# A change to a kernel

A Trainium2 kernel in raw Bass. Each change is traced through the code before it is run; then its result is given, and at the end why.

## The inputs

From the reference program:

~~~python
kernel_name = 'mk_perceiver_d2_seqx_r8_ce5e40'
~~~

The reference program's inputs, by name, type and shape:

~~~text
x: float32 [8, 64, 256]
ctx_2048: float32 [8, 128, 256]
L0_xattn_Wq: float32 [256, 256]
L0_xattn_bq: float32 [256]
L0_xattn_Wkv: float32 [256, 512]
L0_xattn_bkv: float32 [512]
L0_xattn_Wp: float32 [256, 256]
L0_xattn_bp: float32 [256]
L0_attn_Wq: float32 [256, 2048]
L0_attn_Wk: float32 [256, 2048]
L0_attn_Wv: float32 [256, 2048]
L0_attn_Wo: float32 [2048, 256]
L0_attn_lambda_init: float32 [16]
L0_ffn_w_gate: float32 [256, 8]
L0_ffn_w_gate_up: float32 [8, 256, 256]
L0_ffn_w_down: float32 [8, 128, 256]
L0_ffn_w_sh_gate_up: float32 [256, 1024]
L0_ffn_w_sh_down: float32 [512, 256]
L1_xattn_q_w: float32 [256, 2048]
L1_xattn_q_b: float32 [2048]
L1_xattn_k_w: float32 [256, 2048]
L1_xattn_k_b: float32 [2048]
L1_xattn_v_w: float32 [256, 2048]
L1_xattn_v_b: float32 [2048]
L1_xattn_ki_w: float32 [256, 2048]
L1_xattn_ki_b: float32 [2048]
L1_xattn_vi_w: float32 [256, 2048]
L1_xattn_vi_b: float32 [2048]
L1_xattn_o_w: float32 [2048, 256]
L1_xattn_o_b: float32 [256]
L1_xattn_nq_s: float32 [2048]
L1_xattn_nkt_s: float32 [2048]
L1_xattn_nki_s: float32 [2048]
L1_attn_W_latent: float32 [256, 128]
L1_attn_b_latent: float32 [128]
L1_attn_W_d: float32 [256, 2048]
L1_attn_b_d: float32 [2048]
L1_attn_W_proj: float32 [2048, 256]
L1_attn_b_proj: float32 [256]
L1_ffn_Wg: float32 [8, 256]
L1_ffn_w1: float32 [8, 704, 256]
L1_ffn_w3: float32 [8, 704, 256]
L1_ffn_w2: float32 [8, 256, 704]
~~~

## The kernel

This version passes the check below. Parts that the changes do not touch are left out, as marked.

~~~python
from contextlib import ExitStack
import numpy as np
import concourse.bass as bass
from concourse import mybir
ALU = mybir.AluOpType
ACT = mybir.ActivationFunctionType
AX = mybir.AxisListType
F32 = mybir.dt.float32
F32R = mybir.dt.float32r
BF16 = mybir.dt.bfloat16
I16 = mybir.dt.int16
I32 = mybir.dt.int32
U32 = mybir.dt.uint32
P = 128
D = 256
C2 = D // P
B, T = 8, 64
NT = B * T // P
NTOK = B * T
S = 128
NKT = B
# ... lines 22 to 25 left out
E0, E1 = 8, 8
CH0 = 12
CH1 = 11
CHUNKS = 6
# ... lines 30 to 35 stand in the diff
SENT = -3.0e38
WA, WB = 768, 512
L0A = (0, 16, 512, 256)
VG = 4
# ... lines 40 to 53 left out
    def up(self):
        self.n += 1
        return self.base + self.n
def build(nc, x_in, ctx_in, w_x0, w_l0a, w_l0f, w_l1p, w_l1x, w_l1a, w_l1f, gates, vecs, rows, ident_in, mask_in, rope_in, rotm_in, wl_in, out):
    with ExitStack() as top:
        def sem(name):
            return top.enter_context(nc.semaphore(name))
        def sb(name, shape, dt=F32, ctx=top):
            return ctx.enter_context(nc.sbuf_tensor(name, shape, dt))
        ps = top.enter_context(nc.psum_tensor("ps", [P, 8, 512], F32))
        x = sb("x", [P, NT, D])
        xn = sb("xn", [P, NT, D])
# ... lines 66 to 72 left out
        ident = sb("ident", [P, P])
# ... lines 74 to 82 left out
        gate = sb("gate", [P, 2, C2, 8])
# ... lines 84 to 86 left out
        xg = sb("xg", [P, GATHERS, D], ctx=mw)
        xgt = sb("xgt", [P, 2, C2, P], ctx=mw)
        act_g = sb("act_g", [P, 2, WIDE], ctx=mw)
        hx = sb("hx", [P, WIDE], ctx=mw)
        hx_hi = sb("hx_hi", [P, 2, WIDE], F32R, mw)
        hx_lo = sb("hx_lo", [P, 2, WIDE], F32R, mw)
        og = sb("og", [P, 2, D], ctx=mw)
        place_j = sb("place_j", [P, 8, P], F32R, mw)
# ... lines 95 to 100 left out
        ctx = sb("ctx", [P, NKT, D])
        below = sb("below", [P, P], BF16)
        ones_bf = sb("ones_bf", [P, P], BF16)
        before = sb("before", [P, NT, 8], BF16)
        count_j = sb("count_j", [P, P], I32)
# ... lines 106 to 139 left out
        x0 = {n: sem("x0_" + n) for n in (
            "wx_hi", "filled", "mm", "ke", "ve", "dve", "q2", "vr", "vq", "qrep", "kint", "kd", "k1", "kres", "k2", "krep", "idbf", "vti", "vi_t", "vi", "pta",
            "turn", "qkt", "s", "nm", "nb", "e", "pt", "pv", "rs", "out", "y", "at_t", "at_hi", "at_lo")}
# ... lines 143 to 145 left out
        ff = {n: sem("ff_" + n) for n in ("lg", "dve", "shift", "e", "comb", "gates", "g", "sg", "h", "hhi", "hlo", "ev")}
        l1 = {n: sem("l1_" + n) for n in ("set", "sqq", "kst", "qst", "sqk", "acck", "accq", "accp", "ms", "var", "placed", "s", "se", "dve", "sh", "e", "p", "t", "te", "u", "uhi", "ulo", "ohi", "olo")}
        la = {n: sem("la_" + n) for n in ("wl", "tab", "kd", "km", "lt", "lte", "dve", "q", "qm", "qe", "s", "sh", "e", "p", "t", "te", "pv", "ohi", "olo")}
        again = {
# ... lines 150 to 156 stand in the diff
        gather_landed = [sem("gather_landed_%d" % r) for r in range(GATHERS)]
        added = sem("added")
        sums_set, xn_stored, WV = wv_hi, wv_lo, H // VG
        def mo_at(name, n):
            return again[name][1] + n
# ... lines 162 to 176 left out
        def token_halves(pe, n):
            if n is None:
                return [slice(0, NTOK)]
            return first_halves(pe, n)
        def first_halves(pe, n):
            for k in range(2):
                pe.wait_ge(ln_lo, 2 * n + k - 1)
                yield slice(k * NTOK // 2, (k + 1) * NTOK // 2)
        def apart(eng):
            eng.sem_inc(passed, 1)
        def load_block(sp, n, k, m, src, stage, skip=0, first=False):
# ... lines 188 to 198 left out
        def load_first(sp, src, stage, skip=0):
# ... lines 200 to 309 left out
        def ln_dve_split(dve, n, base=0):
            for j in range(2):
                bank, hi, lo = ln_views(j, base)
                dve.wait_ge(ln_hi, 2 * n + j + 1)
                nc.vector.tensor_tensor(lo, bank, hi.bitcast(F32), ALU.subtract).then_inc(ln_lo, 1)
# ... lines 315 to 322 left out
        def busy(pe, bank, count):
            for _ in range(count):
                nc.tensor.matmul(ps[:, bank, :], ident_bf[:], ident_bf[:].unsqueeze(1).broadcast_to([P, 4, P]), start=True, stop=True)
# ... lines 326 to 337 left out
        def ln_act(act, n, base=0):
            for j in range(2):
                bank, hi, _ = ln_views(j, base)
                act.wait_ge(ln_t, 2 * n + j + 1)
                nc.scalar.activation(hi, bank, ACT.Copy).then_inc(ln_hi, 1)
# ... lines 343 to 366 left out
        def flat(ap):
            return ap.rearrange("p a b -> p (a b)")
# ... lines 369 to 378 left out
        pt = sb("pt", [P, RING, B * S], BF16, m0)
# ... lines 380 to 389 left out
        vi = sb("vi", [P, NKT, D], BF16, m0)
        qkt = sb("qkt", [P, 2, NTOK + B * S], BF16, m0)
        ei = flat(kres[:]).bitcast(I16).rearrange("p (r n) -> p r n", r=RING)
        vf = acc[:].rearrange("p (c n) -> p c n", c=C2)
        nm = sb("nm", [P, 3], ctx=m0)
        nb = sb("nb", [P, 3], ctx=m0)
# ... lines 396 to 419 left out
        h_hi = sb("h_hi", [P, 2, 512], F32R, m2)
        h_lo = sb("h_lo", [P, 2, 512], F32R, m2)
# ... lines 422 to 427 left out
        sq = flat(soft[:])
        rk = flat(xn[:, 2:4, :]).rearrange("p (g k) -> p g k", g=4)
# ... lines 430 to 440 left out
        dtl = sb("dtl", [P, NT, P], ctx=m4)
        m4.close()
        mc.close()
# ... lines 444 to 451 stand in the diff
        chosen = sb("chosen", [P, NT, 8], BF16, m5)
        chosen4 = sb("chosen4", [P, NT, 8, 4], BF16, m5)
        shift = sb("shift", [P, NT, 8], ctx=m5)
        over = sb("over", [32, P], BF16, m5)
        slot1 = sb("slot1", [P, NT, 8], ctx=m5)
        own = sb("own", [P, 3, NT], ctx=m5)
        own_i = sb("own_i", [P, 2 * NT], I32, m5)
        own_tile = sb("own_tile", [P, 2 * NT], I32, m5)
        own_row = sb("own_row", [P, 2 * NT], I32, m5)
        in_tile = sb("in_tile", [P, 2 * NT, SLOTS], ctx=m5)
        token_v = sb("token_v", [P, 2 * NT, SLOTS], F32R, m5)
        tile_at = sb("tile_at", [P, SLOTS], ctx=m5)
        begun = sb("begun", [P, SLOTS, 8], ctx=m5)
        begun_sum = sb("begun_sum", [P, SLOTS], ctx=m5)
        expert_of = sb("expert_of", [P, SLOTS], I32, m5)
        gather_idx = sb("gather_idx", [P, SLOTS], U32, m5)
        scatter_idx = sb("scatter_idx", [P, SLOTS], U32, m5)
        unused = sb("unused", [P, SLOTS], ctx=m5)
        second = sb("second", [P, NT, 8], ctx=m5)
        own_w = sb("own_w", [P, 2, NT], ctx=m5)
        own_w_hi = sb("own_w_hi", [P, 2 * NT], F32R, m5)
        own_w_lo = sb("own_w_lo", [P, 2 * NT], F32R, m5)
        weight_v = sb("weight_v", [P, 2 * NT, 2 * SLOTS], F32R, m5)
        slot_w = sb("slot_w", [P, SLOTS], ctx=m5)
# ... lines 476 to 482 stand in the diff
        sums_d = nc.dram_tensor("sums_d", (NTOK + P, D), F32)
        mu = ExitStack()
        ptx = sb("ptx", [P, 2, 4, 2, 2 * T], ctx=mu)
# ... lines 486 to 488 left out
        def setup_sync(sp):
            sp.dma_start(row[:], rows).then_inc(row_loaded, 16)
            sp.dma_start(x[:, 0:2, :], x_in[:, 0:2, :]).then_inc(x_loaded[0], 16)
            sp.dma_start(ident[:], ident_in).then_inc(ident_loaded, 16)
# ... lines 493 to 500 left out
            for dst, src in ((vec, vecs), (mask, mask_in), (rope, rope_in), (gate, gates), (rotm, rotm_in), (wl, wl_in)):
# ... lines 502 to 507 left out
        def setup_pool(pool):
# ... lines 509 to 514 left out
            nc.gpsimd.tensor_tensor(row_lo, row[:, 0:2 * D], row_hi.bitcast(F32), ALU.subtract).then_inc(row_lo_done, 1)
# ... lines 516 to 521 left out
        row_hi, row_lo, row_one = wa_hi[0:1, 0, 0:2 * D], wa_lo[0:1, 0, 0:2 * D], wa_hi[0:1, 1, 0:P]
# ... lines 523 to 527 left out
        def l0x_pe_before(pe):
            def context(h):
                pe.wait_ge(ctx_loaded[h], 16)
                for c in range(C2):
                    for k in range(4):
                        last = nc.tensor.transpose(ps[:, CT_BANK[h] + c, k * P:(k + 1) * P], ctx[:, 4 * h + k, c * P:(c + 1) * P], ident[:])
# ... lines 534 to 593 left out
        def l0x_turn_values(pe, c):
            pe.wait_ge(x0["vti"], 2 * (c + 1))
            pe.wait_ge(x0["qkt"], (3, 6)[c])
            for k in range(NKT):
                last = nc.tensor.transpose(bank_bf(1)[:, k * P:(k + 1) * P], vti[:, c, k * P:(k + 1) * P], ident_bf[:])
            last.then_inc(x0["vi_t"], 1)
# ... lines 600 to 602 left out
        def l0x_turn(pe, pair, part):
            if pair and part:
                pe.wait_ge(x0["qkt"], 2 * pair + part)
            if pair == 1:
                pe.wait_ge(x0["qkt"], 2)
            if (pair, part) in ((1, 1), (3, 0)):
                pe.wait_ge(x0["vi"], pair // 2 + 1)
# ... lines 610 to 613 left out
            last.then_inc(x0["turn"], 1)
# ... lines 615 to 620 left out
        def l0x_pe_unit(pe, n):
            k, a, t, pair, u = n % 8, (n % 8) // 4, n % 4, n // 8, (n // 8) % 2
            if n < UNITS:
                if k == 0 and n:
                    pe.wait_ge(x0["qkt"], 2 * pair + 2)
# ... lines 626 to 629 left out
                for j in range(2):
                    if n == 0:
                        pe.wait_ge(x0["qkt"], j + 1)
# ... lines 633 to 635 left out
            if n >= VL:
# ... lines 637 to 639 left out
                if kp == 0 and q % 4 == 0:
                    pe.wait_ge(x0["vi"], q // 4 + 1)
                if n - VL in ACT_CASTS:
                    pe.wait_ge(x0["pta"], ACT_CASTS.index(n - VL) + 1)
                else:
                    pe.wait_ge(x0["pt"], n - VL + 1 - sum(m < n - VL for m in ACT_CASTS))
# ... lines 646 to 655 left out
        def l0x_out(pe, c, tiles):
            pe.wait_ge(x0["at_lo"], c + 1)
# ... lines 658 to 661 left out
        def l0x_pe(pe):
            l0x_pe_before(pe)
            for n in range(UNITS + VL):
# ... lines 665 to 667 left out
                if n == UNITS:
                    pe.wait_ge(x0["qkt"], H)
# ... lines 670 to 688 left out
        def wx_low(pool, k, n):
            pool.wait_ge(x0["wx_hi"], n)
            cols = slice(k * D, (k + 1) * D)
            nc.gpsimd.tensor_tensor(wx_lo[:, :, cols], wx[:, :, cols], wx_hi[:, :, cols].bitcast(F32), ALU.subtract).then_inc(wx_split, 1)
        def l0x_pool_units(pool):
            def unit(n):
# ... lines 695 to 698 left out
                nc.gpsimd.tensor_copy(pt[:, r, :], pti[:, r, :]).then_inc(x0["pt"], 1)
            def bias(n):
                col, b = 2 * (n // 8) + (n % 4) * H + n % 8 // 4, n % 3
                pool.wait_ge(x0["nm"], n + 1)
                if n >= 3:
                    pool.wait_ge(x0["e"], n - 2)
                nc.gpsimd.tensor_scalar(nb[:, b:b + 1], nm[:, b:b + 1], qs[:, col:col + 1], LN255, ALU.mult, ALU.add).then_inc(x0["nb"], 1)
            def value_ints(c, j):
                pool.wait_ge(x0["vq"], c + 1)
                nc.gpsimd.tensor_tensor(vti[:, c, j * 512:(j + 1) * 512], vf[:, c, j * 512:(j + 1) * 512], rnd[:, :].broadcast_to([P, 512]), ALU.subtract).then_inc(x0["vti"], 1)
            for n in range(UNITS + CAST):
# ... lines 710 to 715 left out
                if n == 5:
                    pool.wait_ge(row_hi_done, 4)
                    nc.gpsimd.tensor_tensor(out_lo, row[:, R_BP:R_BP + D], out_hi.bitcast(F32), ALU.subtract).then_inc(row_lo_done, 1)
# ... lines 719 to 722 left out
        def l0x_sync(sp):
            for n in range(UNITS):
                r = n % RING
                sp.wait_ge(x0["e"], n + 1)
                if n >= RING:
                    sp.wait_ge(x0["pt"], n - RING + 1)
                sp.dma_start_transpose(pti[:, r, :].rearrange("p (k q) -> p k q", q=P), ei[:, r, :]).then_inc(turned_in[r], 16)
        def l0x_act(act):
            act.wait_ge(row_loaded, 16)
            act.wait_ge(set_up, 1)
            nc.scalar.activation(row_one, ones[0:1, :], ACT.Copy).then_inc(row_hi_done, 1)
            nc.scalar.activation(row_hi, row[:, 0:2 * D], ACT.Copy).then_inc(row_hi_done, 1)
            act.wait_ge(wk_loaded, 16)
            nc.scalar.activation(wx_hi[:, :, D:2 * D], wx[:, :, D:2 * D], ACT.Copy).then_inc(x0["wx_hi"], 1)
            def weights_hi(k):
                nc.scalar.activation(wx_hi[:, :, k * D:(k + 1) * D], wx[:, :, k * D:(k + 1) * D], ACT.Copy).then_inc(x0["wx_hi"], 1)
            for h in range(2):
                act.wait_ge(ct_t, h + 1)
                nc.scalar.activation(ct_hi[:, :, 512 * h:512 * (h + 1)], ps[:, CT_BANK[h]:CT_BANK[h] + 2, :], ACT.Copy).then_inc(ct_hi_done, 1)
            act.wait_ge(wx_loaded, 16)
            weights_hi(2)
            for j in range(2):
                bank = ln_views(j, CT_BANK[0])[0]
                act.wait_ge(ln_t, j + 1)
                nc.scalar.activation(xt_full[:, :, 2 * j * P:2 * (j + 1) * P].rearrange("p c (t n) -> p t c n", n=P), bank, ACT.Copy).then_inc(ln_hi, 1)
            weights_hi(3)
            nc.scalar.activation(out_one, ones[0:1, :], ACT.Copy).then_inc(row_hi_done, 1)
            nc.scalar.activation(out_hi, row[:, R_BP:R_BP + D], ACT.Copy).then_inc(row_hi_done, 1)
# ... lines 751 to 755 left out
            def values(c):
                act.wait_ge(x0["mm"], 4 + c)
                nc.scalar.activation(vf[:, c, :], flat(ps[:, V_BANK[c]:V_BANK[c] + 2, :]), ACT.Identity, bias=vec[:, XVB + c:XVB + c + 1]).then_inc(x0["ve"], 1)
            def key_part(r, j):
                ready, src, done = (x0["kd"], kf, x0["k1"]) if r == 0 else (x0["kres"], kres, x0["k2"])
                act.wait_ge(ready, j + 1)
                nc.scalar.activation(slot_of(k_rep, r, 4 * j), head_bits(src, 4 * j), ACT.Copy).then_inc(done, 1)
# ... lines 763 to 768 left out
            for r in range(1, 3):
                nc.scalar.activation(slot_of(q_rep, r, 0), slot_of(q_rep, 0, 0), ACT.Copy).then_inc(x0["qrep"], 1)
            key_part(1, 0)
            key_part(1, 1)
            for part in range(2):
                cols = slice(PART * P * part, min(PART * P * (part + 1), NTOK + B * S))
                act.wait_ge(x0["turn"], part + 1)
# ... lines 776 to 779 left out
            def unit(n):
# ... lines 781 to 787 left out
                nc.scalar.activation(ei[:, n % RING, :], slot(n), ACT.Exp, bias=nb[:, n % 3:n % 3 + 1],
                                     scale=qs[:, col:col + 1], accum_out=sums[:, u, k:k + 1]).then_inc(x0["e"], 1)
# ... lines 790 to 882 left out
                nc.vector.tensor_copy(qkt[:, pair % 2, cols], turn_bank(pair, part)[:, 0:cols.stop - cols.start]).then_inc(x0["qkt"], 1)
# ... lines 884 to 897 left out
                    nc.vector.tensor_reduce(nm[:, n % 3:n % 3 + 1], slot(n), AX.X, ALU.max, negate=True).then_inc(x0["nm"], 1)
# ... lines 899 to 904 left out
                nc.vector.scalar_tensor_tensor(xt_lo[:, c, :], ps[:, 1 + c, :], vs[:, c:c + 1], xt_hi[:, c, :].bitcast(F32), ALU.mult, ALU.subtract).then_inc(x0["at_lo"], 1)
# ... lines 906 to 914 left out
                    nc.vector.tensor_copy(vi[:, :, k * P:(k + 1) * P], bank_bf(1).rearrange("p (k d) -> p k d", d=P)).then_inc(x0["vi"], 1)
# ... lines 916 to 1190 left out
        def ffn_down(m, u, bank, r0, r1, first, final, closing=False):
# ... lines 1192 to 1231 left out
        def l0f_pe(pe):
            ln_pe(pe, 2, 4, idle=(2, 10, 2, 2))
            pe.wait_ge(ff["gates"], 2)
            def down(m, u):
# ... lines 1236 to 1573 left out
        def l1x_dve(dve):
# ... lines 1575 to 1588 left out
                nc.vector.tensor_copy(per_p[:, 0:1], idx_p[:, 0:1]).then_inc(mo["table"], 1)
                dve.wait_ge(mo["table"], mo_at("table", 1))
                nc.vector.tensor_scalar(idx_p[:, 1:2], idx_p[:, 0:1], 3, None, ALU.bitwise_and).then_inc(mo["table"], 1)
                dve.wait_ge(mo["table"], mo_at("table", 2))
                nc.vector.tensor_scalar(per_p[:, 1:2], idx_p[:, 1:2], float(P), 0.5, ALU.mult, ALU.add).then_inc(mo["table"], 1)
                nc.vector.tensor_scalar(per_p[:, 3:4], idx_p[:, 1:2], 0.0, None, ALU.is_equal).then_inc(mo["table"], 1)
                dve.wait_ge(mo["table"], mo_at("table", 4))
                nc.vector.tensor_tensor(per_p[:, 1:2], per_p[:, 1:2], per_p[:, 3:4], ALU.subtract).then_inc(mo["table"], 1)
                nc.vector.tensor_scalar(per_p[:, 2:3], per_p[:, 0:1], float(NTOK + 1), None, ALU.add).then_inc(mo["table"], 1)
                nc.vector.tensor_scalar(per_p[:, 4:5], per_p[:, 0:1], float(P // 2), None, ALU.is_ge).then_inc(mo["table"], 1)
                nc.vector.tensor_scalar(per_p[:, 5:6], per_p[:, 0:1], float(P // 2), None, ALU.is_lt).then_inc(mo["table"], 1)
                nc.vector.tensor_scalar(below[:], count_j[:], per_p[:, 0:1], None, ALU.is_ge).then_inc(mo["table"], 1)
                nc.vector.tensor_scalar(before[:], count_j[:, 0:32].rearrange("p (e k) -> p e k", k=4)[:, :, 0].unsqueeze(1).broadcast_to([P, NT, 8]), per_p[:, 0:1], float(P), ALU.is_gt, ALU.mult).then_inc(mo["table"], 1)
# ... lines 1602 to 1634 left out
            def scaled(m, u):
                nc.vector.tensor_tensor(mx[:, 4 * u:4 * u + 4], mx[:, 4 * u:4 * u + 4], rms[:, NKT:NKT + NT], ALU.mult).then_inc(l1["sh"], 1)
            def weights(m, u):
# ... lines 1638 to 1642 left out
            def mixed(pair, c):
                dve.wait_ge(l1["uhi"], 2 * pair + c + 1)
                nc.vector.tensor_tensor(by_pair(u_lo, c), mixed_in_bank(), by_pair(u_hi, c).bitcast(F32), ALU.subtract).then_inc(l1["ulo"], 1)
            def outs(h, u):
                dve.wait_ge(l1["ohi"], h + 1)
                nc.vector.scalar_tensor_tensor(ot_lo[:, u, 0, :], ps[:, VALUE_BANK[u], :], vec[:, bass.ds(h + VB, 1)], ot_hi[:, u, 0, :].bitcast(F32), ALU.add, ALU.subtract).then_inc(l1["olo"], 1)
# ... lines 1649 to 1679 left out
            nc.vector.tensor_tensor(rk, rk, rms[:, NKT:NKT + NT].unsqueeze(2).broadcast_to([P, NT, S]), ALU.mult).then_inc(l1["placed"], 1)
            dve.wait_ge(l1["placed"], 2)
# ... lines 1682 to 1807 left out
        def l1a_act(act):
# ... lines 1809 to 1813 left out
            def table(k, n):
# ... lines 1815 to 1822 left out
            nc.scalar.activation(parts[:], ps[:, 2, 2 * T:2 * T + H + 2], ACT.Copy).then_inc(la["tab"], 1)
# ... lines 1824 to 1827 left out
            nc.scalar.activation(lat[:].rearrange("p t d -> p (t d)"), ps[:, 3, :], ACT.Copy).then_inc(la["lte"], 1)
            def turned(j):
                act.wait_ge(la["t"], j + 1)
                nc.scalar.activation(flat(dtl[:]), ps[:, 2, :], ACT.Copy).then_inc(la["te"], 1)
# ... lines 1832 to 1860 left out
        def l1a_dve(dve):
# ... lines 1862 to 1864 left out
            def keys():
# ... lines 1866 to 1870 left out
                nc.vector.tensor_tensor(flat(krot[:]), flat(krot[:]), flat(kodd[:]), ALU.add).then_inc(la["km"], 1)
# ... lines 1872 to 1874 left out
            def rotated(j):
                dve.wait_ge(la["qm"], 2 * j + 2)
                nc.vector.tensor_tensor(flat(qrot[:]), flat(qrot[:]), flat(qodd[:]), ALU.add).then_inc(la["qe"], 1)
            def outs(j, u):
                dve.wait_ge(la["ohi"], j + 1)
                for a in range(2):
                    last = nc.vector.tensor_tensor(by_batch(ot_lo[:, u, a, :]), banks45f(a),
                                                   by_batch(ot_hi[:, u, a, :]).bitcast(F32), ALU.subtract)
                last.then_inc(la["olo"], 1)
            def shifted(j):
                c = Count(count_of(j))
                dve.wait_ge(la["s"], j + 1)
                if j not in MASK_PE:
                    nc.vector.tensor_tensor(groups(st), groups(ps[:, 3, :]), mask[:].unsqueeze(1).broadcast_to([P, 8, T]), ALU.add).then_inc(la["dve"], 1)
                    dve.wait_ge(la["dve"], c.up())
                nc.vector.tensor_reduce(mx[:], groups(masked_of(j)), AX.X, ALU.max, negate=True).then_inc(la["dve"], 1)
                dve.wait_ge(la["dve"], c.up())
                nc.vector.tensor_scalar(mx[:], mx[:], HD ** -0.5, None, ALU.mult).then_inc(la["sh"], 1)
            def weights(j, u):
# ... lines 1894 to 1902 left out
            for j in range(STEPS):
# ... lines 1904 to 1909 left out
                weights(j, j % 2)
# ... lines 1911 to 1916 left out
        def slot_of_tile(m):
            return (m - 1) % RAWS
        def tiles_sync(sp):
            def load_tile(r, slot, first):
                sp.dma_start(tw[:, slot, :, :], w_l1f[bass.ds(first, CHUNKS)].rearrange("k p m -> p k m")).then_inc(tile_loaded[r], 16)
# ... lines 1922 to 1926 left out
            for k in range(2):
                sp.wait_ge(ln_xn, 2 * 5 + k + 1)
                sp.dma_start(xn_d[k * 2 * P:(k + 1) * 2 * P].rearrange("(t p) d -> p t d", p=P), xn[:, 2 * k:2 * k + 2, :]).then_inc(xn_stored, 16)
            sp.wait_ge(mo["expert"], mo_at("expert", 1))
            for m in range(1, TILES):
                r = m % RAWS
                e = sp.value_load(expert_of[0:1, m:m + 1], min_val=0, max_val=E1 - 1)
                if m >= RAWS:
                    sp.wait_ge(mo["up"], mo_at("up", m - RAWS + 1))
                    sp.wait_ge(mo["dw_lo"], mo_at("dw_lo", m - RAWS + 1))
                pair = e // 2
# ... lines 1938 to 1944 stand in the diff
                sp.dma_start(out[:, 2 * k:2 * k + 2, :], x[:, 2 * k:2 * k + 2, :]).then_inc(stored, 16)
            sp.wait_ge(stored, 32)
        def up_banks(m):
            return 3 * (m % 2)
        def up_gate(m, g):
            return flat(ps[:, up_banks(m):up_banks(m) + 3, :])[:, g * WIDE:(g + 1) * WIDE]
        def l1f_pe(pe):
            ln_pe(pe, 5, 4, idle=(2, 10, 2, 2))
            for k in range(2):
                pe.wait_ge(ln_hi, 2 * 5 + k + 1)
                for t in half(k):
                    for c in range(C2):
                        last = nc.tensor.matmul(ps[:, 6, 8 * t:8 * t + 8], xt_full[:, c, t * P:(t + 1) * P], gate[:, 1, c, :], start=c == 0, stop=c == 1)
            last.then_inc(mo["logits"], 1)
            busy(pe, 2, 8)
            pe.wait_ge(mo["chosen"], mo_at("chosen", 1))
            pe.wait_ge(mo["table"], mo_at("table", 10))
            ranks = ps[:, 7, 0:8 * NT].rearrange("p (t e) -> p t e", t=NT)
            nc.tensor.matmul(ranks, below[:], chosen[:], start=True, stop=False, skip_group_check=True)
            for t in range(1, NT):
                nc.tensor.matmul(ranks[:, t:NT, :], ones_bf[:], chosen[:, 0:NT - t, :], start=False, stop=False, skip_group_check=True)
            pe.wait_ge(mo["chosen"], mo_at("chosen", 2))
            for t in range(NT):
                last = nc.tensor.matmul(ps[0:32, 6, 0:P], chosen4[:, t, :, :].rearrange("p e k -> p (e k)"), ones_bf[:], start=t == 0, stop=t == NT - 1)
            last.then_inc(mo["counts"], 1)
            pe.wait_ge(mo["over"], mo_at("over", 1))
# ... lines 1971 to 1993 stand in the diff
                pe.wait_ge(mo["x_copied"], mo_at("x_copied", m + 1))
                pe.wait_ge(tile_loaded[r], TURNED + 16 * (m // RAWS + 1))
                if m >= 2:
                    pe.wait_ge(mo["h"], mo_at("h", m - 1))
                for g in range(2):
# ... lines 1999 to 2004 stand in the diff
                pe.wait_ge(mo["dw_lo"], mo_at("dw_lo", m + 1))
                pe.wait_ge(mo["h_lo"], mo_at("h_lo", m + 1))
                if m:
                    pe.wait_ge(mo["scaled"], mo_at("scaled", m))
                for k in range(CHUNKS):
# ... lines 2010 to 2034 stand in the diff
                pool.wait_ge(mo["scaled"], mo_at("scaled", m + 1))
                if m:
                    pool.wait_ge(added, 16 * m)
                else:
                    pool.wait_ge(sums_set, WV + 32)
                nc.gpsimd.indirect_dma_start(sums_d[:, :], bass.IndirectOffsetOnAxis(scatter_idx[:, m:m + 1], 0), og[:, m % 2, :], None, compute_op=ALU.add).then_inc(added, 16)
# ... lines 2041 to 2050 stand in the diff
                    gather(m + 3)
        def l1f_act(act):
            def x_copy(m):
# ... lines 2054 to 2064 stand in the diff
                nc.scalar.activation(act_g[:, m % 2, P:WIDE - P], up_gate(m, 0)[:, P:WIDE - P], ACT.Silu).then_inc(mo["gate"], 1)
            def h_high(m):
                act.wait_ge(mo["h"], mo_at("h", m + 1))
                if m >= 2:
                    act.wait_ge(mo["down"], mo_at("down", m - 1))
                nc.scalar.activation(hx_hi[:, m % 2, :], hx[:], ACT.Copy).then_inc(mo["h_hi"], 1)
            def down_high(m):
                r, u = m % RAWS, m % 2
                act.wait_ge(tile_loaded[r], TURNED + 16 * (m // RAWS + 1))
                if m >= 2:
                    act.wait_ge(mo["down"], mo_at("down", m - 1))
                nc.scalar.activation(dw_hi[:, u, :, :], tw[:, slot_of_tile(m), :, 4 * P:6 * P], ACT.Copy).then_inc(mo["dw_hi"], 1)
            load_table(act, ACT.Silu)
            down_high(0)
            for j in range(2):
                act.wait_ge(ln_t, 2 * 5 + j + 1)
                nc.scalar.activation(xt_full[:, :, 2 * j * P:2 * (j + 1) * P].rearrange("p c (t n) -> p t c n", n=P), ln_views(j, 4)[0], ACT.Copy).then_inc(ln_hi, 1)
            act.wait_ge(mo["shift"], mo_at("shift", 1))
            nc.scalar.activation(shift[:], shift[:], ACT.Tanh).then_inc(mo["tanh"], 1)
            x_copy(0)
            act.wait_ge(mo["masks"], mo_at("masks", 2))
            for m in range(TILES):
# ... lines 2087 to 2095 stand in the diff
            nc.vector.memset(logit[:, :, 8:16], SENT)
            dve.wait_ge(mo["table"], mo_at("table", 10))
            nc.vector.tensor_scalar(tile_at[:], count_j[:, 0:SLOTS], float(P), None, ALU.mult).then_inc(mo["table"], 1)
            ln_dve_norm(dve, 5)
# ... lines 2100 to 2106 left out
            nc.vector.tensor_tensor(shift[:], best[:, :, 0:1].broadcast_to([P, NT, 8]), best[:, :, 1:2].broadcast_to([P, NT, 8]), ALU.add).then_inc(step, 1)
# ... lines 2108 to 2116 left out
            nc.vector.tensor_copy(chosen4[:].rearrange("p t e k -> p (t e) k"), chosen[:].rearrange("p t e -> p (t e)").unsqueeze(2).broadcast_to([P, NT * 8, 4])).then_inc(mo["chosen"], 1)
# ... lines 2118 to 2120 left out
            dve.wait_ge(mo["ranks"], mo_at("ranks", 1))
            nc.vector.tensor_tensor(slot1[:], ps[:, 7, 0:8 * NT].rearrange("p (t e) -> p t e", t=NT), chosen[:], ALU.mult).then_inc(step, 1)
            dve.wait_ge(step, c.up())
            nc.vector.tensor_reduce(own[:, 1, :], slot1[:], AX.X, ALU.max).then_inc(step, 1)
            nc.vector.tensor_reduce(own[:, 2, :], slot1[:], AX.X, ALU.add).then_inc(step, 1)
            c.up()
            dve.wait_ge(step, c.up())
            nc.vector.tensor_tensor(own[:, 0, :], own[:, 2, :], own[:, 1, :], ALU.subtract).then_inc(step, 1)
# ... lines 2129 to 2134 stand in the diff
            dve.wait_ge(step, c.up())
            def places(k):
                cols = slice(4 * k, 4 * k + 4)
                nc.vector.tensor_tensor(place_j[:, cols, :], count_j[:].unsqueeze(1).broadcast_to([P, 4, P]), own_row[:, cols].unsqueeze(2).broadcast_to([P, 4, P]), ALU.is_equal).then_inc(mo["place"], 1)
            places(0)
            nc.vector.tensor_tensor(in_tile[:], count_j[:, 0:SLOTS].unsqueeze(1).broadcast_to([P, 8, SLOTS]), own_tile[:].unsqueeze(2).broadcast_to([P, 8, SLOTS]), ALU.is_equal).then_inc(step, 1)
# ... lines 2141 to 2153 stand in the diff
            dve.wait_ge(step, c.up())
            nc.vector.scalar_tensor_tensor(scatter_idx[:], unused[:], -1.0, ps[:, 6, 0:SLOTS], ALU.add, ALU.add).then_inc(mo["scatter_at"], 1)
            dve.wait_ge(mo["tanh"], mo_at("tanh", 1))
            nc.vector.tensor_scalar(shift[:], shift[:], 1.0, 0.5, ALU.add, ALU.mult).then_inc(step, 1)
            dve.wait_ge(step, c.up())
            nc.vector.tensor_tensor(shift[:], shift[:], chosen[:], ALU.mult).then_inc(step, 1)
            nc.vector.tensor_tensor(second[:], slot1[:], own[:, 1, :].unsqueeze(2).broadcast_to([P, NT, 8]), ALU.is_equal).then_inc(step, 1)
# ... lines 2161 to 2164 left out
            nc.vector.tensor_reduce(own_w[:, 1, :], second[:], AX.X, ALU.add).then_inc(step, 1)
            nc.vector.tensor_tensor(shift[:], shift[:], second[:], ALU.subtract).then_inc(step, 1)
            c.up()
            dve.wait_ge(step, c.up())
            nc.vector.tensor_reduce(own_w[:, 0, :], shift[:], AX.X, ALU.add).then_inc(step, 1)
            dve.wait_ge(step, c.up())
            nc.vector.tensor_copy(own_w_hi[:], flat(own_w[:])).then_inc(step, 1)
            dve.wait_ge(step, c.up())
            nc.vector.tensor_tensor(own_w_lo[:], flat(own_w[:]), own_w_hi[:].bitcast(F32), ALU.subtract).then_inc(step, 1)
            dve.wait_ge(step, c.up())
            for part, cols in ((own_w_hi, slice(0, SLOTS)), (own_w_lo, slice(SLOTS, 2 * SLOTS))):
                last = nc.vector.tensor_tensor(weight_v[:, :, cols], in_tile[:], part[:].bitcast(F32).unsqueeze(2).broadcast_to([P, 8, SLOTS]), ALU.mult)
            last.then_inc(mo["weight_v"], 1)
            def product(m):
# ... lines 2179 to 2195 stand in the diff
            def down_low(m):
                r, u = m % RAWS, m % 2
                dve.wait_ge(mo["dw_hi"], mo_at("dw_hi", m + 1))
                nc.vector.tensor_tensor(dw_lo[:, u, :, :], tw[:, slot_of_tile(m), :, 4 * P:6 * P], dw_hi[:, u, :, :].bitcast(F32), ALU.subtract).then_inc(mo["dw_lo"], 1)
            dve.wait_ge(mo["expert"], mo_at("expert", 1))
            nc.vector.tensor_scalar(odd_of[:], expert_of[:], 1, None, ALU.bitwise_and).then_inc(step, 1)
            dve.wait_ge(step, c.up())
            for k in range(2):
# ... lines 2204 to 2228 stand in the diff
        def _(sp):
            setup_sync(sp)
            for src, stage in zip((w_l0a, w_l0f, w_l1p, w_l1x, w_l1a), (L0A, L0F, L1P, L1X, L1A)):
                if stage is L0A:
# ... lines 2233 to 2282 left out
def kernel(**inputs):
# ... lines 2284 to 2312 left out
    cols = [g[k].reshape(H, P).T for k in ("L1_xattn_q_b", "L1_xattn_ki_b", "L1_xattn_vi_b", "L1_xattn_nq_s", "L1_xattn_nki_s", "L1_attn_b_d")]
# ... lines 2314 to 2316 left out
    ident = _np.eye(P, dtype=_np.float32)
# ... lines 2318 to 2340 left out
~~~

## The check

Each version is built for the chip and then run in the instruction-level simulator with its race detector on. The run must end, and the outputs must be finite and agree with the reference within bounds. A version can fail by a data race, a semaphore race, a deadlock, NaN or inf, wrong values, a read of memory that it has not written, or a refusal by the build. The simulator fills memory that was never written with NaN and refuses most reads of bytes that still belong to an earlier tile. The race detector takes semaphore waits and drains, with what follows from them, as order. Queue order serves between TensorE's matmuls and transposes, except in the row-tile case below; on another engine it does not order a compute instruction's write after an earlier compute instruction's read, whatever the distance. It also counts as data races, when nothing orders them, two engines on one PSUM bank and 32-partition quadrant, reads included; two matmuls from different row tiles of one tiling mode into one bank and quadrant; and two Pool instructions in which different Q7 cores both read or both write the same 16 partitions, the cores being counted from each operand's start partition. A wait on an engine's compute instruction covers its earlier compute instructions. Most reads of SBUF or PSUM bytes last written under another tensor's name are refused, padding included.

## Change 1, to the kernel above

~~~diff
--- before.py
+++ after.py
@@ -30,6 +30,7 @@
 WIDE = CHUNKS * P
 TILES, SLOTS, RAWS, GATHERS = 15, 16, 4, 4
 LAST = TILES - 1
+PLACED = TILES - 2
 ROUND = 12582912.0
 LN255 = float(np.log(255.0))
 RING = 4
@@ -150,7 +151,7 @@
             "logits": ("wx_hi", 3), "chosen": ("filled", 2), "counts": ("mm", 5), "over": ("ke", 2), "ranks": ("ve", 2), "token_v": ("dve", 13), "place": ("q2", 1),
             "tokens": ("vr", 2), "weight_v": ("vq", 2), "weights": ("qrep", 3), "dve": ("kint", 2), "shift": ("kd", 2), "tanh": ("k1", 2), "expert": ("kres", 2),
             "gather_at": ("k2", 2), "scatter_at": ("krep", 2), "x_t": ("idbf", 3), "x_copied": ("vti", 4),
-            "masks": ("turn", 16), "last_at": ("qkt", 16), "placed": ("at_lo", 2), "total": ("y", 1), "h_hi": ("vi", 2), "h_lo": ("vi_t", 2), "dw_hi": ("pta", 2), "dw_lo": ("out", 8), "up": ("s", 64), "gate": ("nm", 64), "h": ("nb", 64),
+            "masks": ("turn", 16), "first_at": ("e", 64), "row_hi": ("pt", 62), "last_at": ("qkt", 16), "placed": ("at_lo", 2), "total": ("y", 1), "h_hi": ("vi", 2), "h_lo": ("vi_t", 2), "dw_hi": ("pta", 2), "dw_lo": ("out", 8), "up": ("s", 64), "gate": ("nm", 64), "h": ("nb", 64),
             "down": ("pv", 64), "scaled": ("rs", 8), "count": ("at_t", 2), "table": ("at_hi", 2)}
         mo = {n: x0[first] for n, (first, _) in again.items()}
         tile_loaded, TURNED = turned_in, 16 * H * NT // RING
@@ -444,8 +445,11 @@
         m5 = ExitStack()
         odd_of = sb("odd_of", [P, SLOTS], I32, m5)
         masks = sb("masks", [P, 2, SLOTS], ctx=m5)
-        last_id = sb("last_id", [P, 1], ctx=m5)
-        last_at = sb("last_at", [P, NT, P], ctx=m5)
+        first_at = sb("first_at", [P, NT, P], ctx=m5)
+        last_id = sb("last_id", [P, 2], ctx=m5)
+        last_at = sb("last_at", [P, 2, NT, P], F32R, m5)
+        og_hi = sb("og_hi", [P, 2, D], F32R, m5)
+        og_lo = sb("og_lo", [P, 2, D], F32R, m5)
         logit = sb("logit", [P, NT, 16], ctx=m5)
         best = sb("best", [P, NT, 8], ctx=m5)
         marked = sb("marked", [P, NT, 16], ctx=m5)
@@ -476,7 +480,7 @@
         slot_w_lo = sb("slot_w_lo", [P, SLOTS], ctx=m5)
         dw_hi = sb("dw_hi", [P, 2, CHUNKS, D], F32R, m5)
         dw_lo = sb("dw_lo", [P, 2, CHUNKS, D], F32R, m5)
-        sb("spare_up", [P, 4384], ctx=m5)
+        sb("spare_up", [P, 2304], ctx=m5)
         tw = sb("tw", [P, RAWS, CHUNKS, 6 * P], ctx=m5)
         m5.close()
         xn_d = nc.dram_tensor("xn_d", (NTOK, D), F32)
@@ -1938,7 +1942,7 @@
                 odd = nc.s_assert_within(e - 2 * pair, 0, 1, skip_runtime_bounds_check_because="the lowest bit of e")
                 first = nc.s_assert_within(pair * CH1 + odd * (CHUNKS - 1), 0, 4 * CH1 - CHUNKS, skip_runtime_bounds_check_because="four pairs of CH1 chunks")
                 load_tile(r, slot_of_tile(m), first)
-            sp.wait_ge(added, 16 * LAST)
+            sp.wait_ge(added, 16 * PLACED)
             sp.dma_start(x[:], sums_d[0:NTOK].rearrange("(t p) d -> p t d", p=P)).then_inc(xn_stored, 16)
             for k in range(2):
                 sp.wait_ge(mo["total"], mo_at("total", k + 1))
@@ -1971,23 +1975,28 @@
             nc.tensor.matmul(ranks, over[:], before[0:32], start=False, stop=True, skip_group_check=True).then_inc(mo["ranks"], 1)
             nc.tensor.matmul(ps[:, 5, 0:8], over[:], before[0:32, 0, :], start=True, stop=True).then_inc(mo["ranks"], 1)
             busy(pe, 2, 8)
+            pe.wait_ge(mo["first_at"], mo_at("first_at", 1))
+            for c in range(C2):
+                for t in range(NT):
+                    last = nc.tensor.matmul(ps[:, 4, c * P:(c + 1) * P], xn[:, t, c * P:(c + 1) * P], first_at[:, t, :], start=t == 0, stop=t == NT - 1)
+            last.then_inc(mo["x_t"], 1)
             pe.wait_ge(mo["token_v"], mo_at("token_v", 1))
             for k in range(2):
                 pe.wait_ge(mo["place"], mo_at("place", k + 1))
                 for j in range(4 * k, 4 * k + 4):
                     last = nc.tensor.matmul(ps[:, 6, 0:SLOTS], place_j[:, j, :], token_v[:, j, :], start=j == 0, stop=j == 7)
             last.then_inc(mo["tokens"], 1)
-            busy(pe, 2, 12)
-            pe.wait_ge(mo["weight_v"], mo_at("weight_v", 1))
-            for j in range(8):
-                last = nc.tensor.matmul(ps[:, 7, 0:2 * SLOTS], place_j[:, j, :], weight_v[:, j, :], start=j == 0, stop=j == 7)
-            last.then_inc(mo["weights"], 1)
+            def slot_weights():
+                pe.wait_ge(mo["weight_v"], mo_at("weight_v", 1))
+                for j in range(8):
+                    last = nc.tensor.matmul(ps[:, 7, 0:2 * SLOTS], place_j[:, j, :], weight_v[:, j, :], start=j == 0, stop=j == 7)
+                last.then_inc(mo["weights"], 1)
             def gathered(m):
-                pe.wait_ge(gather_landed[m % GATHERS], 16 * (m // GATHERS + 1))
-                if m:
-                    pe.wait_ge(mo["x_copied"], mo_at("x_copied", m))
+                r = (m - 1) % GATHERS
+                pe.wait_ge(gather_landed[r], 16 * ((m - 1) // GATHERS + 1))
+                pe.wait_ge(mo["x_copied"], mo_at("x_copied", m))
                 for c in range(C2):
-                    last = nc.tensor.transpose(ps[:, 6, c * P:(c + 1) * P], xg[:, m % GATHERS, c * P:(c + 1) * P], ident[:])
+                    last = nc.tensor.transpose(ps[:, 6, c * P:(c + 1) * P], xg[:, r, c * P:(c + 1) * P], ident[:])
                 last.then_inc(mo["x_t"], 1)
             def up(m):
                 u, r = m % 2, m % RAWS
@@ -1999,6 +2008,8 @@
                     for k in range(CHUNKS):
                         for c in range(C2):
                             last = nc.tensor.matmul(up_gate(m, g)[:, k * P:(k + 1) * P], tw[:, slot_of_tile(m), k, (2 * g + c) * P:(2 * g + c + 1) * P], xgt[:, u, c, :], start=c == 0, stop=c == 1)
+                        if m == LAST and g == 1 and k == 1:
+                            last.then_inc(mo["up"], 1)
                 last.then_inc(mo["up"], 1)
             def down(m):
                 u = m % 2
@@ -2010,25 +2021,41 @@
                     cols = slice(k * P, (k + 1) * P)
                     last = mm3(ps[:, 7, 0:D], (hx_hi[:, u, cols], hx_lo[:, u, cols]), (dw_hi[:, u, k, :], dw_lo[:, u, k, :]), k == 0, k == CHUNKS - 1)
                 last.then_inc(mo["down"], 1)
-            gathered(0)
-            busy(pe, 2, 2)
+            busy(pe, 2, 1)
             for m in range(TILES + 1):
                 if m < TILES:
                     up(m)
+                if m == 0:
+                    slot_weights()
                 if m + 1 < TILES:
                     gathered(m + 1)
-                if m:
+                if m and m < TILES:
                     down(m - 1)
-            pe.wait_ge(mo["last_at"], mo_at("last_at", NT))
-            pe.wait_ge(mo["scaled"], mo_at("scaled", TILES))
+            down_last(pe)
+            rows_placed(pe, PLACED)
+            rows_placed(pe, LAST)
+        def down_last(pe):
+            for i, k in enumerate((3, 4, 5, 0, 1, 2)):
+                if i % 3 == 0:
+                    pe.wait_ge(mo["h"], mo_at("h", TILES + i // 3))
+                last = nc.tensor.matmul(ps[:, 6, 0:D], hx[:, k * P:(k + 1) * P], tw[:, slot_of_tile(LAST), k, 4 * P:6 * P], start=i == 0, stop=i == CHUNKS - 1)
+            last.then_inc(mo["down"], 1)
+        def rows_placed(pe, m):
+            i = m - PLACED
+            if i == 0:
+                pe.wait_ge(mo["last_at"], mo_at("last_at", 2 * NT))
+            pe.wait_ge(mo["scaled"], mo_at("scaled", m + 1))
             for t in range(NT):
-                nc.tensor.matmul(last_rows(t // 2)[:, t % 2, :], last_at[:, t, :], og[:, LAST % 2, :], start=True, stop=True).then_inc(mo["placed"], 1)
+                nc.tensor.matmul(last_rows(t // 2)[:, t % 2, :], last_at[:, i, t, :], og_hi[:, i, :], start=i == 0 and t % 2 == 0, stop=False, skip_group_check=True)
+                last = nc.tensor.matmul(last_rows(t // 2)[:, t % 2, :], last_at[:, i, t, :], og_lo[:, i, :], start=False, stop=i == 1 and t % 2 == 1, skip_group_check=True)
+                if i == 1 and t % 2 == 1:
+                    last.then_inc(mo["placed"], 1)
         def last_rows(k):
             return ps[:, up_banks(LAST - 1) + k, :].rearrange("p (t d) -> p t d", t=2)
         def l1f_pool(pool):
             def gather(m):
-                r = m % GATHERS
-                if m >= GATHERS:
+                r = (m - 1) % GATHERS
+                if m > GATHERS:
                     pool.wait_ge(mo["x_t"], mo_at("x_t", m - GATHERS + 1))
                 nc.gpsimd.indirect_dma_start(xg[:, r, :], None, xn_d[:, :], bass.IndirectOffsetOnAxis(gather_idx[:, m:m + 1], 0)).then_inc(gather_landed[r], 16)
             def scatter(m):
@@ -2041,10 +2068,10 @@
             ln_pool(pool, 5)
             pool.wait_ge(mo["gather_at"], mo_at("gather_at", 1))
             pool.wait_ge(xn_stored, WV + 32)
-            for m in range(3):
+            for m in range(1, 3):
                 gather(m)
             pool.wait_ge(mo["scatter_at"], mo_at("scatter_at", 1))
-            for m in range(LAST + 2):
+            for m in range(PLACED + 2):
                 if m >= 2:
                     scatter(m - 2)
                 if m + 3 < TILES:
@@ -2054,11 +2081,17 @@
                 act.wait_ge(mo["x_t"], mo_at("x_t", m + 1))
                 if m >= 2:
                     act.wait_ge(mo["up"], mo_at("up", m - 1))
-                nc.scalar.activation(flat(xgt[:, m % 2, :, :]), ps[:, 6, 0:D], ACT.Copy).then_inc(mo["x_copied"], 1)
+                nc.scalar.activation(flat(xgt[:, m % 2, :, :]), ps[:, 6 if m else 4, 0:D], ACT.Copy).then_inc(mo["x_copied"], 1)
             def gate_of(m):
                 act.wait_ge(mo["up"], mo_at("up", m + 1))
                 if m >= 2:
                     act.wait_ge(mo["h"], mo_at("h", m - 1))
+                if m == LAST:
+                    nc.scalar.activation(act_g[:, m % 2, WIDE - P:WIDE], up_gate(m, 0)[:, WIDE - P:WIDE], ACT.Silu, scale=masks[:, 1, m:m + 1])
+                    nc.scalar.activation(act_g[:, m % 2, 3 * P:WIDE - P], up_gate(m, 0)[:, 3 * P:WIDE - P], ACT.Silu).then_inc(mo["gate"], 1)
+                    nc.scalar.activation(act_g[:, m % 2, P:3 * P], up_gate(m, 0)[:, P:3 * P], ACT.Silu)
+                    nc.scalar.activation(act_g[:, m % 2, 0:P], up_gate(m, 0)[:, 0:P], ACT.Silu, scale=masks[:, 0, m:m + 1]).then_inc(mo["gate"], 1)
+                    return
                 ends = slice(0, P), slice(WIDE - P, WIDE)
                 for k in range(2):
                     nc.scalar.activation(act_g[:, m % 2, ends[k]], up_gate(m, 0)[:, ends[k]], ACT.Silu, scale=masks[:, k, m:m + 1])
@@ -2087,9 +2120,13 @@
                 gate_of(m)
                 if m + 1 < TILES:
                     x_copy(m + 1)
-                h_high(m)
-                if m + 1 < TILES:
+                if m < LAST:
+                    h_high(m)
+                if m + 1 < LAST:
                     down_high(m + 1)
+            for m in (PLACED, LAST):
+                act.wait_ge(mo["down"], mo_at("down", m + 1))
+                nc.scalar.activation(og_hi[:, m - PLACED, :], ps[:, 7 if m < LAST else 6, 0:D], ACT.Copy, scale=slot_w[:, m:m + 1]).then_inc(mo["row_hi"], 1)
         def l1f_dve(dve):
             c = Count(mo_at("dve", 0))
             step = mo["dve"]
@@ -2129,6 +2166,14 @@
             dve.wait_ge(step, c.up())
             nc.vector.tensor_scalar(own_i[:], flat(own[:, 0:2, :]), -1.0, None, ALU.add).then_inc(step, 1)
             dve.wait_ge(step, c.up())
+            nc.vector.tensor_tensor(first_at[:], count_j[:].unsqueeze(1).broadcast_to([P, NT, P]), own_i[:, 0:NT].unsqueeze(2).broadcast_to([P, NT, P]), ALU.is_equal).then_inc(mo["first_at"], 1)
+            dve.wait_ge(mo["ranks"], mo_at("ranks", 2))
+            dve.wait_ge(mo["table"], mo_at("table", 11))
+            nc.vector.tensor_tensor(begun[:], ps[:, 5, 0:8].unsqueeze(1).broadcast_to([P, SLOTS, 8]), tile_at[:].unsqueeze(2).broadcast_to([P, SLOTS, 8]), ALU.is_le).then_inc(step, 1)
+            dve.wait_ge(step, c.up())
+            nc.vector.tensor_reduce(begun_sum[:], begun[:], AX.X, ALU.add).then_inc(step, 1)
+            dve.wait_ge(step, c.up())
+            nc.vector.tensor_scalar(expert_of[:], begun_sum[:], -1.0, None, ALU.add).then_inc(mo["expert"], 1)
             nc.vector.tensor_scalar(own_tile[:], own_i[:], 7, None, ALU.arith_shift_right).then_inc(step, 1)
             nc.vector.tensor_scalar(own_row[:], own_i[:], P - 1, None, ALU.bitwise_and).then_inc(step, 1)
             c.up()
@@ -2141,13 +2186,6 @@
             dve.wait_ge(step, c.up())
             nc.vector.tensor_tensor(token_v[:], in_tile[:], token1[:].rearrange("p k t -> p (k t)").unsqueeze(2).broadcast_to([P, 8, SLOTS]), ALU.mult).then_inc(mo["token_v"], 1)
             places(1)
-            dve.wait_ge(mo["ranks"], mo_at("ranks", 2))
-            dve.wait_ge(mo["table"], mo_at("table", 11))
-            nc.vector.tensor_tensor(begun[:], ps[:, 5, 0:8].unsqueeze(1).broadcast_to([P, SLOTS, 8]), tile_at[:].unsqueeze(2).broadcast_to([P, SLOTS, 8]), ALU.is_le).then_inc(step, 1)
-            dve.wait_ge(step, c.up())
-            nc.vector.tensor_reduce(begun_sum[:], begun[:], AX.X, ALU.add).then_inc(step, 1)
-            dve.wait_ge(step, c.up())
-            nc.vector.tensor_scalar(expert_of[:], begun_sum[:], -1.0, None, ALU.add).then_inc(mo["expert"], 1)
             dve.wait_ge(mo["tokens"], mo_at("tokens", 1))
             nc.vector.tensor_scalar(gather_idx[:], ps[:, 6, 0:SLOTS], -1.0, 0.0, ALU.add, ALU.max).then_inc(mo["gather_at"], 1)
             nc.vector.tensor_scalar(unused[:], ps[:, 6, 0:SLOTS], 0.0, per_p[:, 2:3], ALU.is_equal, ALU.mult).then_inc(step, 1)
@@ -2179,17 +2217,23 @@
                 dve.wait_ge(mo["gate"], mo_at("gate", m + 1))
                 if m:
                     dve.wait_ge(mo["h_lo"], mo_at("h_lo", m))
+                if m == LAST:
+                    dve.wait_ge(mo["up"], mo_at("up", TILES + 1))
+                    for k in range(2):
+                        cols = slice(3 * P * (1 - k), 3 * P * (2 - k))
+                        dve.wait_ge(mo["gate"], mo_at("gate", TILES + k))
+                        nc.vector.tensor_tensor(hx[:, cols], act_g[:, m % 2, cols], up_gate(m, 1)[:, cols], ALU.mult).then_inc(mo["h"], 1)
+                    return
                 nc.vector.tensor_tensor(hx[:], act_g[:, m % 2, :], up_gate(m, 1), ALU.mult).then_inc(mo["h"], 1)
             def scaled(m):
                 dve.wait_ge(mo["down"], mo_at("down", m + 1))
+                if m >= PLACED:
+                    dve.wait_ge(mo["row_hi"], mo_at("row_hi", m - PLACED + 1))
+                    nc.vector.scalar_tensor_tensor(og_lo[:, m - PLACED, :], ps[:, 7 if m < LAST else 6, 0:D], slot_w[:, m:m + 1], og_hi[:, m - PLACED, :].bitcast(F32), ALU.mult, ALU.subtract).then_inc(mo["scaled"], 1)
+                    return
                 if m >= 2:
                     dve.wait_ge(added, 16 * (m - 1))
                 nc.vector.tensor_scalar(og[:, m % 2, :], ps[:, 7, 0:D], slot_w[:, m:m + 1], None, ALU.mult).then_inc(mo["scaled"], 1)
-            dve.wait_ge(mo["weights"], mo_at("weights", 1))
-            nc.vector.tensor_copy(slot_w_lo[:], ps[:, 7, SLOTS:2 * SLOTS]).then_inc(step, 1)
-            dve.wait_ge(step, c.up())
-            nc.vector.tensor_tensor(slot_w[:], ps[:, 7, 0:SLOTS], slot_w_lo[:], ALU.add).then_inc(step, 1)
-            dve.wait_ge(step, c.up())
             def h_low(m):
                 dve.wait_ge(mo["h_hi"], mo_at("h_hi", m + 1))
                 nc.vector.tensor_tensor(hx_lo[:, m % 2, :], hx[:], hx_hi[:, m % 2, :].bitcast(F32), ALU.subtract).then_inc(mo["h_lo"], 1)
@@ -2204,25 +2248,34 @@
                 nc.vector.tensor_scalar(masks[:, k, :], odd_of[:], float(k), per_p[:, 4 + k:5 + k], ALU.is_equal, ALU.max).then_inc(mo["masks"], 1)
             def last_places():
                 dve.wait_ge(mo["scatter_at"], mo_at("scatter_at", 1))
-                nc.vector.tensor_copy(last_id[:], scatter_idx[:, LAST:TILES]).then_inc(step, 1)
+                nc.vector.tensor_copy(last_id[:], scatter_idx[:, PLACED:TILES]).then_inc(step, 1)
                 dve.wait_ge(step, c.up())
-                for t in range(NT):
-                    nc.vector.tensor_scalar(last_at[:, t, :], count_j[:], float(t * P), last_id[:, 0:1], ALU.add, ALU.is_equal).then_inc(mo["last_at"], 1)
+                for i in range(2):
+                    for t in range(NT):
+                        nc.vector.tensor_scalar(last_at[:, i, t, :], count_j[:], float(t * P), last_id[:, i:i + 1], ALU.add, ALU.is_equal).then_inc(mo["last_at"], 1)
+            def slot_weights():
+                dve.wait_ge(mo["weights"], mo_at("weights", 1))
+                nc.vector.tensor_copy(slot_w_lo[:], ps[:, 7, SLOTS:2 * SLOTS]).then_inc(step, 1)
+                dve.wait_ge(step, c.up())
+                nc.vector.tensor_tensor(slot_w[:], ps[:, 7, 0:SLOTS], slot_w_lo[:], ALU.add).then_inc(step, 1)
+                dve.wait_ge(step, c.up())
             down_low(0)
             for m in range(TILES + 1):
                 if m < TILES:
                     product(m)
+                if m == 0:
+                    slot_weights()
                 if m:
                     scaled(m - 1)
-                if m < TILES:
+                if m < LAST:
                     h_low(m)
-                if m + 1 < TILES:
+                if m + 1 < LAST:
                     down_low(m + 1)
                 if m == 0:
                     last_places()
             dve.wait_ge(xn_stored, WV + 48)
             for k in range(2):
-                dve.wait_ge(mo["placed"], mo_at("placed", 2 * k + 2))
+                dve.wait_ge(mo["placed"], mo_at("placed", k + 1))
                 nc.vector.tensor_tensor(x[:, 2 * k:2 * k + 2, :], x[:, 2 * k:2 * k + 2, :], last_rows(k), ALU.add).then_inc(mo["total"], 1)
         block = top.enter_context(nc.Block())
         @block.sync
~~~

### Trace

1. The hunks, in order.
   - PLACED = 13.
   - Aliases `first_at` on `e` (base 64) and `row_hi` on `pt` (base 62).
   - SBUF: `first_at`; `last_id` doubled; `last_at` doubled and F32R; `og_hi`, `og_lo`; `spare_up` 4384 to 2304.
   - SP: waits `added` 16*13.
   - PE: tile 0 from `xn` and `first_at` into bank 4; `slot_weights` after `up(0)`; gather slots renumbered; an extra `up` increment; `down_last` into bank 6; `rows_placed` into banks 3 and 4.
   - Pool: gathers 1..14, scatters 0..12.
   - ACT: `x_copy(0)` reads bank 4; the last gate in two halves; two `og_hi` casts.
   - DVE: `first_at`, expert block moved up, last product in two halves, `og_lo`, `slot_weights` moved, `last_places` for two tiles, `placed` counts.

2. Are the semaphore bases right? `x0["e"]` gets one increment per unit. Its siblings `s`, `nm`, `nb`, `pv` have base 64, so 64 fits. `pt` is skipped for `ACT_CASTS`, and `pta` has base 2, so 64 - 2 = 62. The bases agree.

3. Space. The additions are 2048 B for `first_at`, 2048 for `last_at`, 2048 for `og_hi`, 2048 for `og_lo` and 4 for `last_id`: about 8192 B. The spare gives back 2080*4 = 8320 B. The end does not grow. `tw` moves about 128 B down, and everything from `logit` to `dw_lo` moves about 8 KiB up. Which older tensors lie below those bytes is left out. The early writers there include `memset(logit...)`, `down_high(0)` and the load of tile 0, whose guards are partly left out. This remains a residual risk, with no fault printed.

4. Tile 0. `first_at[:, t, :]` compares `count_j` with `own_i[:, 0:NT]`, after `dve.wait_ge(step, c.up())` on `own_i`. Only the smaller slot of each token is compared; could a larger slot fall in tile 0? Each tile has one expert (`expert_of`) and a token's two experts differ, so its larger slot is in a later tile. The matmul gives `xn.T @ first_at`, features by slots, the layout that the transposes gave. Both operands are F32. Bank 4 held LN transposes read by ACT; PE has waited `ln_hi` 2*5+2 before the second half of the logits. `start` for c=1 clears the bank's bits, but group c=0 is already complete. `xn` is written: PE's own transposes of it waited for `ln_xn`. An unused slot gets zeros, which are finite.

5. `x_t` counts: tile 0 gives 1, `gathered(m)` gives m+1, as `x_copy(m)` waits. `x_copy(0)` reads bank 4 while DVE reads banks 5 and 6: different banks. `up(1)` writes banks 3, 4, 5; `up(0)` has waited `x_copied` 1, and `slot_weights` has waited `weight_v`, which DVE issues after its read of bank 5.

6. Does the removal of the early weights matmul expose bank 6 or 7? `gathered(1)` writes bank 6 after PE's `slot_weights` waits `weight_v`, which follows DVE's `gather_idx`, `unused` and `scatter_idx` reads. The weights go to bank 7 after the rank reads. `down(0)` overwrites bank 7 only after `h_lo` 1, and DVE issues `h_low(0)` after its `slot_weights`. Both close.

7. Start-up cycle? PE: `up(0)` needs `x_copied` 1, from ACT after `shift` and `x_t` 1; DVE reaches `shift` and `first_at` without `up`. Then `weight_v` needs only `tokens`, issued earlier by PE. DVE `product(0)` needs ACT's gate, which needs `masks` 2, issued by DVE before the loop. No cycle.

8. The moved expert block. `begun` adds one step, `begun_sum` one, each followed by `c.up()`; then `own_tile` and `own_row` add two with two `c.up()`. `ranks` 2 was posted by PE before it waits for `first_at`. SP now loads tiles 1..3 a little earlier, still after `expert` and both `ln_xn` waits.

9. Gathers. Tile 1 uses r=0, threshold 16. Tile 5 uses r=0, threshold 32, and its issue waits `x_t` 2, the transposes of tile 1. Tile 14 has r=1, threshold 64, and waits `x_t` 11, tile 10, also r=1. Pool's m=2 issues `scatter(0)` then `gather(5)`; PE needs tile 5 at m=4, while `down(0)` is at m=1. m=14 issues `scatter(12)`, so `added` reaches 208 = 16*13, as SP waits.

10. The last up. Gate is columns 0..767, up is 768..1535 of three banks. At g=1, k=1 columns to 1023 are done, thus banks 0 and 1 are full and PE goes on in bank 2 alone. ACT, at `up` 15, reads banks 0 and 1. No collision. DVE waits `up` 16 and `gate` 15, then reads up columns 1152..1535 in bank 2 while ACT reads gate columns 0..383 in bank 0. Its second half (768..1151, banks 1 and 2) waits `gate` 16. Closed.

11. `down_last` takes k = 3, 4, 5 at `h` 15 and 0, 1, 2 at `h` 16; DVE's halves are columns 384..767 then 0..383. PE and DVE touch disjoint `hx` columns. The overwrite of `hx` follows `h_lo` 14, thus `h_high(13)`. Bank 6 was last read by `x_copy(14)`, awaited by `up(14)`. `tw` of tile 14 is loaded and F32, as is `hx`. Tile 14 needs no `dw_hi`; `down_high` and `down_low` stop at 13, and `down(13)` waits 14 of both `dw_lo` and `h_lo`, which exist.

12. Casts of the last rows. ACT waits `down` 14, reads bank 7, posts `row_hi` 1; DVE waits it before its own read. Bank 6 likewise with `down` 15 and `row_hi` 2. PE is in bank 6 or waiting at the first cast, and in banks 3 and 4 or waiting at the second. `slot_w` reaches ACT through DVE's `h_lo` and PE's `down`. DVE's `product(14)` precedes `scaled(13)`, and needs nothing from it; ACT's `gate_of(14)` precedes the casts. No cycle.

13. `rows_placed`. Could shared banks lose sums? The start is at i=0, t=0 and t=2 only, one per bank. The Trainium skill's PSUM page says `first_mm` clears a whole bank's bits and a later matmul overwrites where they are clear. So t=1's `og_hi` overwrites columns 256..511, `og_lo` adds, and i=1 adds. Both operands are F32R and engine-written. `last_at` 8 covers both tiles. Banks 3 and 4 were last read for tile 13, before `h_lo` 14.

14. The final add. `placed` counts 1 at t=1 and 2 at t=3 of i=1, and DVE waits k+1. It may read bank 3 while PE writes bank 4: different banks. `xn_stored` WV+48 guards the DMA into `x`. The 13 scattered tiles plus two placed tiles make 15.

15. Weighing: every printed order, count and bank closes. The riskiest new access is the split read of the last up banks, closed by `dve.wait_ge(mo["up"], mo_at("up", TILES + 1))`, the bank split at k == 1, and the order of the halves with `gate` 15 and `gate` 16 as in step 10. The residual risk is the moved addresses of step 3, which could give a race with an older tenant. A pass is forecast.

Verdict before the run: it passes the check (chance of passing: 76 in 100).

### Result

The version passed the check. It also gave the right result on a Trainium2 chip.

## Why change 1 passed

A near version failed with a data race:

~~~text
PsumBankConflict: PSUM bank conflict (core 0): DVE READ(ps) and the earlier Activation READ(ps) both use PSUM bank 1, partitions 0-31, and nothing orders them: the earlier instruction is Activation instruction #695 and engine DVE is only synchronized with Activation instructions through #693.
Prior Instruction I-3339 : ACT Activation out=[dt.float32@act_g_set+640:[[1536, 128], [1, 128]]] in=[dt.float32@ps_set+640:[[4096, 128], [1, 128]], 0, dt.float32@masks_set+30:[[32, 128], [1, 1]], 0] func=ActivationFunctionType.Silu  update:S[x0_nm]++1
[cut]
~~~

From that version to this one (the hunks that bear on the fault; one other is left out):

~~~diff
--- before.py
+++ after.py
@@ -2088,8 +2088,8 @@
                     act.wait_ge(mo["h"], mo_at("h", m - 1))
                 if m == LAST:
-                    nc.scalar.activation(act_g[:, m % 2, 0:P], up_gate(m, 0)[:, 0:P], ACT.Silu, scale=masks[:, 0, m:m + 1])
-                    nc.scalar.activation(act_g[:, m % 2, P:3 * P], up_gate(m, 0)[:, P:3 * P], ACT.Silu).then_inc(mo["gate"], 1)
-                    nc.scalar.activation(act_g[:, m % 2, 3 * P:WIDE - P], up_gate(m, 0)[:, 3 * P:WIDE - P], ACT.Silu)
-                    nc.scalar.activation(act_g[:, m % 2, WIDE - P:WIDE], up_gate(m, 0)[:, WIDE - P:WIDE], ACT.Silu, scale=masks[:, 1, m:m + 1]).then_inc(mo["gate"], 1)
+                    nc.scalar.activation(act_g[:, m % 2, WIDE - P:WIDE], up_gate(m, 0)[:, WIDE - P:WIDE], ACT.Silu, scale=masks[:, 1, m:m + 1])
+                    nc.scalar.activation(act_g[:, m % 2, 3 * P:WIDE - P], up_gate(m, 0)[:, 3 * P:WIDE - P], ACT.Silu).then_inc(mo["gate"], 1)
+                    nc.scalar.activation(act_g[:, m % 2, P:3 * P], up_gate(m, 0)[:, P:3 * P], ACT.Silu)
+                    nc.scalar.activation(act_g[:, m % 2, 0:P], up_gate(m, 0)[:, 0:P], ACT.Silu, scale=masks[:, 0, m:m + 1]).then_inc(mo["gate"], 1)
                     return
                 ends = slice(0, P), slice(WIDE - P, WIDE)
@@ -2221,5 +2221,5 @@
                     dve.wait_ge(mo["up"], mo_at("up", TILES + 1))
                     for k in range(2):
-                        cols = slice(3 * P * k, 3 * P * (k + 1))
+                        cols = slice(3 * P * (1 - k), 3 * P * (2 - k))
                         dve.wait_ge(mo["gate"], mo_at("gate", TILES + k))
                         nc.vector.tensor_tensor(hx[:, cols], act_g[:, m % 2, cols], up_gate(m, 1)[:, cols], ALU.mult).then_inc(mo["h"], 1)
~~~

The tightest place is the last tile's SwiGLU. `up_banks(14)` is 0, so gate columns 0..767 fill bank 0 and the first half of bank 1, and up columns 768..1535 fill the rest of bank 1 and bank 2. DVE starts after the first of two `gate` increments, while ACT still works on the other half.

Here ACT's remaining half reads gate columns 0..383, bank 0. DVE's `slice(3 * P * (1 - k), 3 * P * (2 - k))` with k = 0 reads up columns 1152..1535, bank 2. Columns 768..1151, which touch bank 1, wait for `gate` 16, that is `mo_at("gate", TILES + k)` with k = 1.

The near version took the halves the other way. After `gate` 15, DVE read columns 768..1151 (banks 1 and 2) while ACT still read columns 384..767 (banks 0 and 1). The message names the ACT read at `ps_set+640`, bank 1, which posts `x0_nm`, the alias of `gate`: the last activation, #695. DVE was synchronized only through #693, the one that posted `gate` 15. The DVE instruction is not printed; likely the first half product.

The deciding rule, stated by the check and by the Trainium skill's PSUM page, is that two engines on one bank and quadrant collide, reads included.

The trace in hindsight. Step 10 decided it: it mapped the gate and up halves to banks 0, 1 and 2 and closed on the two `gate` counts, and it also placed the extra `up` increment at column 1023, the end of bank 1. No step's conclusion is false. Step 7's "needs only `tokens`" leaves out DVE's printed wait on `tanh` 1 before `weight_v`; ACT posts `tanh` before `x_copy(0)`, so there is still no cycle. Recounted and right: 8320 B freed against about 8196 B added; gather thresholds 16, 32 and 64; `added` 208; `placed` 1 and 2; `h` 15 and 16. Step 3 left open which older tensors lie under the moved addresses, since those lines are left out; the pass settles that for the checker, and the correct chip result agrees. Step 2 takes the alias bases partly from sibling constants, because the unit count is left out.

To carry over. When a PSUM consumer is split so that two engines work on different parts at once, map each part's columns to 2 KiB banks and check that every overlapping pair of reads stays on different banks, because disjoint columns of one bank still collide.
